# A change to a kernel

A Trainium2 kernel in Tile. Each change is traced through the code before it is run; then its result is given, and at the end why.

## The inputs

The reference program's inputs, by name, type and shape:

~~~text
x: float32 [6250, 256]
src: int32 [100000]
dst: int32 [100000]
L0_gnn_Wq: float32 [256, 256]
L0_gnn_bq: float32 [256]
L0_gnn_Wk: float32 [256, 256]
L0_gnn_bk: float32 [256]
L0_gnn_Wv: float32 [256, 256]
L0_gnn_bv: float32 [256]
L0_gnn_Wo: float32 [256, 256]
L0_gnn_bo: float32 [256]
L0_gnn_W1: float32 [256, 512]
L0_gnn_b1: float32 [512]
L0_gnn_W2: float32 [512, 256]
L0_gnn_b2: float32 [256]
L0_gnn_bn1_g: float32 [256]
L0_gnn_bn1_b: float32 [256]
L0_gnn_bn2_g: float32 [256]
L0_gnn_bn2_b: float32 [256]
L1_gnn_w1: float32 [256, 512]
L1_gnn_b1: float32 [512]
L1_gnn_eps1: float32 []
L1_gnn_w2: float32 [512, 512]
L1_gnn_b2: float32 [512]
L1_gnn_eps2: float32 []
L1_gnn_w3: float32 [512, 256]
L1_gnn_b3: float32 [256]
L1_gnn_eps3: float32 []
~~~

## The kernel

This version passes the check below. Parts that the changes do not touch are left out, as marked.

~~~python
import math
from contextlib import ExitStack
from functools import partial
from types import SimpleNamespace
import concourse.bass as bass
import concourse.tile as tile
from concourse import mybir
from concourse._compat import with_exitstack
FT = mybir.dt.float32
BF = mybir.dt.bfloat16
I32 = mybir.dt.int32
AF = mybir.ActivationFunctionType
OP = mybir.AluOpType
AX = mybir.AxisListType
EN = mybir.EngineType
PSUM = bass.MemoryType.PSUM
DRAM = bass.MemoryType.DRAM
P = 128
NN = 6250
NE = 100000
D = 256
H = 8
C = D // H
BIG = 3.0e38
FB = 125
NFB = 50
# ... lines 27 to 32 stand in the diff
W0 = D + H
SPLIT = 112
DONE = [118 * c - 48 for c in range(NCK)]
PLAN = """
product4:2 s_e:1 flip:1 hot_b0:1 total2:3 add0:2 scan:1 apart0:1 own_v:3 back:1 into_h0:4 add1:2
top:1 lasts:0 att0:3 top0:1 add2:2 top1:1 add3:2 att1:3 top2:1 top3:1 into_h1:4 most:1 statistics:5
store_h:4 add4:2 by_tile:1 add5:2 none:1 largest:1 add6:2 with_own:1 plus_own:1 exponent:1 add7:2
product8:2 apart1:0 turn:3 node0:1 own_w0:1 hot_t0:1 add8:2 node1:1 product12:2 add9:2 node2:1
turned:3 node3:1 own_w1:1 own_s:0 at:1 hot0:0 add10:2 hot1:0 add11:2 add12:2 gathered0:1 add13:2
gathered1:1 add14:2 weight0:1 hot_t1:0 weight1:1 project0:3 weight2:1 weight3:1 project1:3 own_w2:1 exp_ps:1
total0:2 project2:3 total1:2 exp_g:1 product0:1 own_w3:1 project3:3 hot_b1:0
"""
NB = 49
NP = NB * P
LAST = NN - (NB - 1) * P
NT = 784
NEP = NT * P
PADKEY = NP
EP, ER = 112, 7
NCH = 16
UPC = 52
NU = NCH * UPC
NUK = 7
SLOTS = UPC * P
CLAMPED = "block numbers are clamped to the last block on the chip"
GROUPS = [range(g, min(g + 7, NB)) for g in range(0, NB, 7)]
@with_exitstack
def gnn_kernel(ctx: ExitStack, tc: tile.TileContext, a: dict, out: bass.AP):
    nc = tc.nc
    ctx.enter_context(nc.allow_non_contiguous_dma(reason="small loads of columns"))
    const = ctx.enter_context(tc.tile_pool(name="const", bufs=1))
    dram = ctx.enter_context(tc.tile_pool(name="dram", bufs=1, space=DRAM))
    iota = const.tile([P, P], FT, name="iota")
    nc.gpsimd.iota(iota, pattern=[[1, P]], base=0, channel_multiplier=0, allow_small_or_imprecise_dtypes=True)
    iota_p = const.tile([P, 1], FT, name="iota_p")
    nc.gpsimd.iota(iota_p, pattern=[[0, 1]], base=0, channel_multiplier=1, allow_small_or_imprecise_dtypes=True)
    ident = const.tile([P, P], FT, name="ident")
    nc.vector.tensor_scalar(ident, iota, iota_p, None, op0=OP.is_equal)
    ones = const.tile([P, P], FT, name="ones")
    nc.vector.memset(ones, 1.0)
    eps = const.tile([P, 1], FT, name="eps")
    nc.vector.memset(eps, 1e-5)
    def row(pool, name, ap, n):
        t = pool.tile([P, n], FT, name=name)
        nc.sync.dma_start(t, bass.AP(tensor=ap.tensor, offset=ap.offset, ap=[[0, P], [1, n]]))
        return t
    def column(pool, name, ap, n):
        t = pool.tile([P, n], FT, name=name)
        nc.sync.dma_start(t, ap.rearrange("(f p) -> p f", p=P))
        return t
    def weight(pool, name, aps):
        k = aps[0].shape[0] // P
        n = sum(ap.shape[1] for ap in aps)
        t = pool.tile([P, k, n], FT, name=name)
        at = 0
        for ap in aps:
            nc.scalar.dma_start(t[:, :, at : at + ap.shape[1]], ap.rearrange("(k p) n -> p k n", p=P))
            at += ap.shape[1]
        return t
    def halves(engine, to, of):
        for s in (slice(0, SPLIT), slice(SPLIT, FB)):
            engine.dma_start(to(s), of(s))
    def rows_of(ap, b, n=1):
        return ap[b * FB : (b + n) * FB, :].rearrange("(b p) d -> p b d", p=FB)
    def rsqrt(pool, name, var, n, rows=P):
        t = pool.tile([P, n], FT, name=name)
        nc.scalar.activation(t[:rows], var, AF.Sqrt, bias=eps[:rows])
        nc.vector.reciprocal(t[:rows], t[:rows])
        return t
    def layernorm(pool, xs, n):
        mv = pool.tile([P, n, 2], FT, name="ln_mv")
        for k in range(n):
            st = pool.tile([P, 6], FT, name="ln_st")
            nc.vector.bn_stats(st[:FB], xs[k])
            nc.vector.bn_aggr(mv[:FB, k, :], st[:FB])
        r = rsqrt(pool, "ln_r", mv[:FB, :, 1], n, FB)
        m = pool.tile([P, n], FT, name="ln_m")
        nc.vector.scalar_tensor_tensor(m[:FB], mv[:FB, :, 0], -1.0, r[:FB], op0=OP.mult, op1=OP.mult)
        return r, m
    src_t = const.tile([P, NUK * P], I32, name="src_t")
    loc_t = const.tile([P, NUK * P], FT, name="loc_t")
    fst_t = const.tile([P, NUK * P], FT, name="fst_t")
    nodes = const.tile([1, 56], I32, name="nodes")
    def by_chunk(t):
        return t[:, : NCK * CK].rearrange("p (c j) -> p c j", c=NCK)
    src_c, loc_c, lst_c = by_chunk(src_t), by_chunk(loc_t), by_chunk(fst_t)
    loc_d = dram.tile([NCK, CE], BF, name="loc_d")
    fst_d = dram.tile([NCK, CK, P], FT, name="fst_d")
    h_d = dram.tile([P, 2, NN], FT, name="h_d")
    vs_d = dram.tile([NN, W0], FT, name="vs_d")
    x1_d = dram.tile([NN, D], FT, name="x1_d")
    g0_d = dram.tile([NN, D], FT, name="g0_d")
    z_d = dram.tile([NN, 2 * D], FT, name="z_d")
    y_d = dram.tile([NN, D], FT, name="y_d")
    idx = tc.tile_pool(name="idx", bufs=1)
    cp = idx.__enter__()
    idx_ps = tc.tile_pool(name="idx_ps", bufs=1, space=PSUM)
    cps = idx_ps.__enter__()
    def edges(ap, at, rows, n, step=STEP):
        return bass.AP(tensor=ap.tensor, offset=ap.offset + at, ap=[[step, rows], [1, n]])
    def each(ap, at):
        return bass.AP(tensor=ap.tensor, offset=ap.offset + at, ap=[[STEP, 1], [STEP, NCK - 2]])
    def by_two(engine, to, of):
        for s in (slice(0, 48), slice(48, NCK)):
            engine.dma_start(to[s], of[s])
    src, dst = a["src"], a["dst"]
    srow = cp.tile([NCK, CE], I32, name="srow")
    nc.vector.memset(srow[:, :BACK], 0)
    krow = cp.tile([NCK, CE + 2], I32, name="krow")
    nc.vector.memset(krow[:, : BACK + 1], -1)
    nc.vector.memset(krow[:, CE + 1 :], PADKEY)
    at_n = cp.tile([NCK, 1], I32, name="at_n")
    nc.vector.memset(at_n, NN - LASTW)
    for c0, c1 in ((1, 49), (49, NCK - 1)):
        at, n = c0 * STEP, c1 - c0
        nc.scalar.dma_start(srow[c0:c1, :], edges(src, at - BACK, n, CE))
        nc.sync.dma_start(krow[c0:c1, :], edges(dst, at - BACK - 1, n, CE + 2))
        nc.sync.dma_start(at_n[c0:c1, :], edges(dst, at, n, 1))
    nc.scalar.dma_start(srow[0:1, BACK:], edges(src, 0, 1, CE - BACK))
    nc.sync.dma_start(krow[0:1, BACK + 1 :], edges(dst, 0, 1, CE + 1 - BACK))
    nc.scalar.dma_start(srow[NCK - 1 :, :], edges(src, NE - CE, 1, CE))
    nc.sync.dma_start(krow[NCK - 1 :, : CE + 1], edges(dst, NE - CE - 1, 1, CE + 1))
    nc.vector.memset(at_n[0:1, :], 0)
    nc.vector.memset(nodes[:, 0:1], 0)
    nc.vector.memset(nodes[:, NCK - 1 : NCK], NN - LASTW)
    nc.vector.memset(nodes[:, NCK:], NN)
    nc.sync.dma_start(nodes[:, 1 : NCK - 1], each(dst, STEP))
    ahead = cp.tile([1, NCK], I32, name="ahead")
    nc.vector.memset(ahead[:, 0:1], -1)
    nc.sync.dma_start(ahead[:, 1 : NCK - 1], each(dst, STEP - BACK - 1))
    nc.sync.dma_start(ahead[:, NCK - 1 :], edges(dst, NE - CE - 1, 1, 1))
    stop = cp.tile([1, 1], I32, name="stop")
    nc.sync.dma_start(stop, edges(dst, STEP * (NCK - 1), 1, 1))
    line = cp.tile([125, 801], I32, name="line")
# ... lines 167 to 181 left out
    lst = cp.tile([NCK, CK, P], FT, name="lst")
# ... lines 183 to 186 left out
    fst = cp.tile([NCK, CK, P], FT, name="fst")
# ... lines 188 to 192 left out
    for of, to in ((sf, src_c), (loc, loc_c), (lst.rearrange("c j e -> c (j e)"), lst_c)):
        for j0, j1 in ((0, 8), (8, CK)):
# ... lines 195 to 204 left out
    nc.vector.tensor_copy(nodes_f, nodes[:, : NCK + 1])
# ... lines 206 to 217 left out
    nc.vector.tensor_scalar(
        bad[:, 3 * NCK : 3 * NCK + 1], bad[:, 3 * NCK : 3 * NCK + 1], float(NN - LASTW), None, op0=OP.is_lt
    )
    nc.vector.tensor_scalar(
        bad[:, 3 * NCK + 1 :], nodes_f[:, NCK - 2 : NCK - 1], float(NN - P), None, op0=OP.is_gt
# ... lines 223 to 228 left out
    odd_i = cp.tile([1, 1], I32, name="odd_i")
    nc.vector.tensor_copy(odd_i, nodd)
    with (
        tc.tile_pool(name="s0w", bufs=1) as wp,
        tc.tile_pool(name="s0", bufs=2) as sp,
        tc.tile_pool(name="s0_ps", bufs=2, space=PSUM) as pp,
    ):
# ... lines 236 to 238 left out
        for k, name in enumerate(("L0_gnn_bq", "L0_gnn_bk")):
            ap = a[name]
            nc.sync.dma_start(
                b_qk[:, k * D : (k + 1) * D], bass.AP(tensor=ap.tensor, offset=ap.offset, ap=[[0, P], [1, D]])
# ... lines 243 to 276 left out
    flag = nc.values_load(
        odd_i[0:1, 0:1], min_val=0, max_val=NEP, skip_runtime_bounds_check_because="a count of edges and chunks"
# ... lines 279 to 281 left out
    t = SimpleNamespace(**{k: v for k, v in locals().items() if k not in ("t", "ctx")})
# ... lines 283 to 287 left out
def chunked(ctx, tc, a, out, t):
# ... lines 289 to 292 left out
    vs_d, x1_d, g0_d, z_d, y_d = t.vs_d, t.x1_d, t.g0_d, t.z_d, t.y_d
    sizes = [P] * (NCK - 1) + [LASTW]
    def first_nodes():
        got = {}
        def of(c, engine):
            if c in (0, NCK - 1):
                return 0 if c == 0 else NN - LASTW
            if c % 8 == 0 or c == 1:
                c0, c1 = c // 8 * 8, min(c // 8 * 8 + 8, NCK)
                if (engine, c) not in got:
                    _, regs = nc.values_load_multi_w_load_instructions(
                        t.nodes[0:1, c0:c1],
                        engines=[engine],
                        min_val=0,
                        max_val=NN - P,
                        skip_runtime_bounds_check_because="chunks whose rows go past the end take the general path",
                    )
                    got[engine, c] = True
                    got[engine] = regs
            return got[engine][c % 8]
        return of
    def ds(node, c):
        return bass.ds(node, sizes[c])
    def gather(to, table, c, j):
        nc.gpsimd.indirect_dma_start(
            out=to,
            out_offset=None,
            in_=table,
            in_offset=bass.IndirectOffsetOnAxis(ap=src_c[:, c, j : j + 1], axis=0),
        )
# ... lines 323 to 327 left out
    def one_hot(pool, rule, c, **more):
        hot = pool.tile([P, CK, P], FT, name="hot", **more)
        nc.vector.tensor_tensor(
            hot,
            rule[:, None, :P].to_broadcast([P, CK, P]),
            loc_c[:, c, :][:, :, None].to_broadcast([P, CK, P]),
# ... lines 334 to 338 left out
    def by_head(ap):
        return bass.AP(tensor=ap.tensor, offset=ap.offset, ap=[[P, CK], [0, H], [1, P]])
# ... lines 341 to 343 left out
    wp = l0.__enter__()
    h_t = wp.tile([P, 2, NN], FT, name="h_t")
# ... lines 346 to 351 left out
    parts = [(c0, min(512, NN - c0)) for c0 in range(0, NN, 512)]
    stats1 = wp.tile([P, 2, len(parts), 6], FT, name="stats1")
    stats2 = wp.tile([P, 2, len(parts), 6], FT, name="stats2")
    with (
        tc.tile_pool(name="att", bufs=2) as ap,
        tc.tile_pool(name="att_ps", bufs=2, space=PSUM) as pp,
        tc.tile_pool(name="att_rule", bufs=1, space=PSUM) as rp,
    ):
        rule, spare = ruler(rp)
        at_n = spare[:, : CK * 2 * H].rearrange("p (j h) -> p j h", j=CK)
# ... lines 362 to 365 left out
        halves_of = (slice(0, 8), slice(8, CK))
        steps = {}
        def step(f):
            steps[f.__name__] = f
            return f
        def substep(name, f):
            steps[name] = f
        def load(c):
            s = SimpleNamespace(c=c, rows=sizes[c], R=slice(0, sizes[c]))
            s.g = ap.tile([P, CK, W0], FT, name="g", bufs=4)
            for j in range(CK):
                gather(s.g[:, j, :], vs_d, c, j)
            s.fst = ap.tile([CK * H, P], FT, name="fst", bufs=3)
            nc.sync.dma_start(s.fst, by_head(t.fst_d[c]))
            node = first(c, EN.SP)
            s.own = ap.tile([P, W0], FT, name="own", bufs=5)
            nc.sync.dma_start(s.own[s.R], vs_d[ds(node, c), :])
            s.h_own = ap.tile([P, 2, P], FT, name="h_own", bufs=6)
            nc.sync.dma_start(s.h_own[:, :, s.R], t.h_d[:, :, ds(node, c)])
            s.loc_r = ap.tile([P, CE], BF, name="loc_r")
            nc.sync.dma_start(s.loc_r, t.loc_d[c : c + 1, :].to_broadcast([P, CE]))
            s.hot = ap.tile([P, CK, P], FT, name="hot", bufs=3)
            s.hot_b = ap.tile([P, CK, P], BF, name="hot_b")
            s.hot_t = ap.tile([P, CE], BF, name="hot_t")
            s.top = ap.tile([P, CK, H + 1], FT, name="top", bufs=3)
# ... lines 391 to 414 left out
        @step
        def s_e(s):
            s.s_e = ap.tile([P, CK, H], FT, name="s_e")
            nc.scalar.copy(s.s_e, s.g[:, :, D:])
        @step
        def flip(s):
            s.flip = pp.tile([P, P + CK * H], FT, name="flip", bufs=1)
            nc.tensor.transpose(s.flip[: CK * H, :P], s.s_e.rearrange("p j h -> p (j h)"), ident)
        @step
        def scan(s):
            s.up = ap.tile([CK * H, P], FT, name="up")
            nc.vector.tensor_tensor_scan(s.up, s.fst, s.flip[: CK * H, :P], -BIG, OP.add, OP.max)
        @step
        def back(s):
            nc.tensor.transpose(s.flip[:, P:], s.up, ident[: CK * H, : CK * H])
        @step
        def lasts(s):
            nc.scalar.copy(s.top[:, :, H], lst_c[:, s.c, :])
        @step
        def top(s):
            nc.vector.tensor_tensor(
                s.top[:, :, :H],
                s.flip[:, P:].rearrange("p (j h) -> p j h", h=H),
                lst_c[:, s.c, :][:, :, None].to_broadcast([P, CK, H]),
                op=OP.mult,
            )
            s.top3 = ap.tile([P, CK, 3, H + 1], BF, name="top3")
# ... lines 442 to 451 left out
        @step
        def most(s):
            s.most = pp.tile([P, CK, 3, H + 1], FT, name="most", bufs=1)
            for j in range(CK):
# ... lines 456 to 462 left out
        @step
        def own_s(s):
            nc.scalar.copy(s.node[s.R, 0, :], s.own[s.R, D:])
        @step
        def by_tile(s):
# ... lines 468 to 470 left out
            s.by_tile = ap.tile([P, CK, H], FT, name="by_tile")
# ... lines 472 to 474 left out
        @step
        def none(s):
            nc.vector.tensor_tensor(
                s.by_tile[s.R],
                s.by_tile[s.R],
                s.most[s.R, :, 1, H][:, :, None].to_broadcast([s.rows, CK, H]),
                op=OP.add,
            )
        @step
# ... lines 484 to 486 left out
        @step
        def with_own(s):
            nc.vector.tensor_tensor(s.top_s, s.top_s, s.own[s.R, D:], op=OP.max)
        @step
        def plus_own(s):
            nc.vector.tensor_tensor(s.top_s, s.top_s, s.own[s.R, D:], op=OP.add)
        @step
# ... lines 494 to 496 left out
        @step
# ... lines 498 to 500 left out
        @step
        def own_w1(s):
            leaky(s.w_own[s.R])
        @step
        def own_w2(s):
            nc.vector.tensor_tensor(s.w_own[s.R], s.w_own[s.R], s.top_s, op=OP.subtract)
        @step
        def own_w3(s):
            nc.scalar.activation(s.w_own[s.R], s.w_own[s.R], AF.Exp)
        @step
        def at(s):
            s.at_ps = pp.tile([P, 2, 512], FT, name="at_ps", bufs=1)
            s.at_e = s.at_ps[:, :, : 48 * H].rearrange("p q (j k h) -> p q j k h", j=8, k=3)
            for j in range(CK):
# ... lines 515 to 529 left out
        @step
        def weight0(s):
            nc.vector.tensor_tensor(s.s_e, s.s_e, at_n[:, :, :H], op=OP.add)
        @step
        def weight1(s):
            leaky(s.s_e)
        @step
        def weight2(s):
            nc.vector.tensor_tensor(s.s_e, s.s_e, at_n[:, :, H:], op=OP.subtract)
        @step
        def weight3(s):
            nc.vector.tensor_scalar(s.s_e, s.s_e, 0.0, None, op0=OP.min)
        @step
        def exp_ps(s):
            s.w_e = s.at_e[:, :, :, 0, :H]
            for q, js in enumerate(halves_of):
                nc.scalar.activation(s.w_e[:, q, : js.stop - js.start], s.s_e[:, js, :], AF.Exp)
        @step
        def exp_g(s):
            nc.scalar.activation(s.g[:, :, D:], s.s_e, AF.Exp)
        def product(s, j0):
            n = min(4, CK - j0)
# ... lines 552 to 558 left out
        def add_up(s, j):
            if j == 0:
                s.acc = pp.tile([P, W0], FT, name="acc")
            nc.tensor.matmul(s.acc, s.hot[:, j, :], s.g[:, j, :], start=j == 0, stop=j == CK - 1)
        for k in range(2):
            substep(f"gathered{k}", partial(gathered, q=k))
        for k in range(0, CK, 4):
            substep(f"product{k}", partial(product, j0=k))
        for k in range(CK):
            substep(f"add{k}", partial(add_up, j=k))
        @step
# ... lines 570 to 572 left out
        @step
        def total1(s):
            nc.vector.reciprocal(s.total[s.R], s.total[s.R])
        @step
# ... lines 577 to 580 left out
        @step
# ... lines 582 to 584 left out
        @step
# ... lines 586 to 588 left out
        @step
        def att1(s):
            nc.vector.tensor_tensor(s.att[s.R], s.att[s.R], s.own[s.R, :D], op=OP.add)
        @step
# ... lines 593 to 596 left out
        @step
# ... lines 598 to 620 left out
        @step
        def store_h(s):
            nc.scalar.copy(h_t[:, :, ds(first(s.c, EN.Activation), s.c)], s.h_own[:, :, s.R])
        @step
        def statistics(s):
            done = NN if s.c == NCK - 1 else DONE[s.c + 1]
            while todo and sum(parts[todo[0]]) <= done:
                n = todo.pop(0)
# ... lines 629 to 631 left out
        plan = [(name, int(lag)) for name, _, lag in (w.partition(":") for w in PLAN.split())]
        assert len(plan) == len(steps) and {name for name, _ in plan} == set(steps)
        chunks = [load(0), load(1)]
        with tc.manual_schedule(engines={EN.PE, EN.DVE, EN.Activation}):
            for k in range(NCK + max(lag for _, lag in plan)):
                if 0 < k < NCK - 1:
                    chunks.append(load(k + 1))
                for name, lag in plan:
                    if 0 <= k - lag < NCK:
                        steps[name](chunks[k - lag])
    def batchnorm(name, stats):
        g = column(wp, name + "_g", a[f"L0_gnn_{name}_g"], 2)
        b = column(wp, name + "_b", a[f"L0_gnn_{name}_b"], 2)
        mv = wp.tile([P, 2, 2], FT, name=name + "_mv")
        for f in range(2):
            nc.vector.bn_aggr(mv[:, f, :], stats[:, f].rearrange("p c k -> p (c k)"))
        r = t.rsqrt(wp, name + "_r", mv[:, :, 1], 2)
        nc.vector.tensor_tensor(r, r, g, op=OP.mult)
        m = wp.tile([P, 2], FT, name=name + "_m")
        nc.vector.tensor_tensor(m, mv[:, :, 0], r, op=OP.mult)
        nc.vector.tensor_tensor(m, b, m, op=OP.subtract)
        return r, m
    r1, m1 = batchnorm("bn1", stats1)
    with tc.tile_pool(name="s1b", bufs=2) as sp, tc.tile_pool(name="s1b_ps", bufs=4, space=PSUM) as pp:
        for n, (c0, w) in enumerate(parts):
            for f in range(2):
                to = h_t[:, f, c0 : c0 + w]
                nc.vector.tensor_scalar(to, to, r1[:, f : f + 1], m1[:, f : f + 1], op0=OP.mult, op1=OP.add)
            hid = sp.tile([P, 4, 512], FT, name="hid")
            for f in range(4):
                ps = pp.tile([P, 512], FT, name="ps")
                for k in range(2):
                    nc.tensor.matmul(
                        ps[:, :w],
                        w_1[:, k, f * P : (f + 1) * P],
                        h_t[:, k, c0 : c0 + w],
                        start=k == 0,
                        stop=k == 1,
                    )
                nc.scalar.activation(hid[:, f, :w], ps[:, :w], AF.Relu, bias=b_1[:, f : f + 1])
            for f in range(2):
                ps = pp.tile([P, 512], FT, name="ps2")
                for k in range(4):
                    nc.tensor.matmul(
                        ps[:, :w], w_2[:, k, f * P : (f + 1) * P], hid[:, k, :w], start=k == 0, stop=k == 3
                    )
                to = h_t[:, f, c0 : c0 + w]
                nc.vector.scalar_tensor_tensor(to, ps[:, :w], b_2[:, f : f + 1], to, op0=OP.add, op1=OP.add)
                nc.vector.bn_stats(stats2[:, f, n, :], to)
    r2, m2 = batchnorm("bn2", stats2)
    with tc.tile_pool(name="s1c", bufs=2) as sp, tc.tile_pool(name="s1c_ps", bufs=4, space=PSUM) as pp:
        for b0 in range(0, NFB, 5):
            xg = sp.tile([P, 5, D], FT, name="xg", bufs=3)
            halves(nc.sync, lambda s: xg[s], lambda s: rows_of(a["x"], b0, 5)[s])
            for k in range(5):
                b = b0 + k
                hn = sp.tile([P, 2, FB], FT, name="hn")
                tp = pp.tile([P, D], FT, name="tp")
                for f in range(2):
                    nc.scalar.activation(
                        hn[:, f, :],
                        h_t[:, f, b * FB : (b + 1) * FB],
                        AF.Identity,
                        bias=m2[:, f : f + 1],
                        scale=r2[:, f : f + 1],
                    )
                    nc.tensor.transpose(tp[:FB, f * P : (f + 1) * P], hn[:, f, :], ident)
                nc.vector.tensor_tensor(xg[:FB, k, :], xg[:FB, k, :], tp[:FB, :], op=OP.add)
            r, m = t.layernorm(sp, [xg[:FB, k, :] for k in range(5)], 5)
            halves(nc.sync, lambda s: rows_of(x1_d, b0, 5)[s], lambda s: xg[s])
            g0 = sp.tile([P, 5, D], FT, name="g0")
            for k in range(5):
                nc.scalar.activation(
                    g0[:FB, k, :], xg[:FB, k, :], AF.Relu, bias=m[:FB, k : k + 1], scale=r[:FB, k : k + 1]
                )
            halves(nc.scalar, lambda s: rows_of(g0_d, b0, 5)[s], lambda s: g0[s])
    l0.__exit__(None, None, None)
    wp = ctx.enter_context(tc.tile_pool(name="l1w", bufs=1))
    eps1 = wp.tile([P, 3], FT, name="eps1")
    for k in range(3):
        ap = a[f"L1_gnn_eps{k + 1}"]
        nc.sync.dma_start(eps1[:, k : k + 1], bass.AP(tensor=ap.tensor, offset=ap.offset, ap=[[0, P], [1, 1]]))
    nc.vector.tensor_scalar(eps1, eps1, 1.0, None, op0=OP.add)
    g_w1 = weight(wp, "g_w1", [a["L1_gnn_w1"]])
    g_w2 = weight(wp, "g_w2", [a["L1_gnn_w2"]])
    g_w3 = weight(wp, "g_w3", [a["L1_gnn_w3"]])
    g_b1 = column(wp, "g_b1", a["L1_gnn_b1"], 4)
    g_b2 = row(wp, "g_b2", a["L1_gnn_b2"], 2 * D)
    g_b3 = row(wp, "g_b3", a["L1_gnn_b3"], D)
    rule = ruler(ctx.enter_context(tc.tile_pool(name="l1_rule", bufs=1, space=PSUM)))[0]
# ... lines 722 to 735 stand in the diff
            if j in between and work:
                work.pop(0)()
        return ps
    def own_rows(pool, table, c, n, node):
        t = pool.tile([P, n], FT, name="own", bufs=3)
        nc.sync.dma_start(t[: sizes[c]], table[ds(node, c), :])
        return t
    def flip_of(sp, pp, c, own, to):
        R = slice(0, sizes[c])
        def flip():
            n = to.shape[1]
            tp = pp.tile([P, n, P], FT, name="tp")
            for f in range(n):
# ... lines 749 to 756 stand in the diff
            g1 = sp.tile([P, 4, 4 * P], FT, name="g1")
            tt_f = tt.rearrange("p f q n -> p f (q n)")
            def one(f):
                h_ps = pp.tile([P, 4 * P], FT, name="h_ps")
                for k in range(2):
                    nc.tensor.matmul(
                        h_ps[:, :n], g_w1[:, k, f * P : (f + 1) * P], tt_f[:, k, :n], start=k == 0, stop=k == 1
                    )
                nc.scalar.activation(g1[:, f, :n], h_ps[:, :n], AF.Relu, bias=g_b1[:, f : f + 1])
            def two(q):
                c, node = cs[q], nodes[q]
                R = slice(0, sizes[c])
                z_ps = pp.tile([P, 2 * D], FT, name="z_ps", bufs=1)
                for k in range(4):
                    nc.tensor.matmul(
                        z_ps[R], g1[:, k, q * P : q * P + sizes[c]], g_w2[:, k, :], start=k == 0, stop=k == 3
                    )
                z = sp.tile([P, 2 * D], FT, name="z")
                nc.vector.tensor_copy(z[R], z_ps[R])
                nc.sync.dma_start(z_d[ds(node, c), :], z[R])
            return [partial(one, f) for f in range(4)] + [partial(two, q) for q in range(len(cs))]
        for c0 in range(0, NCK, 4):
            cs = list(range(c0, min(c0 + 4, NCK)))
            tt = sp.tile([P, 2, 4, P], FT, name="tt")
            nodes = []
            for q, c in enumerate(cs):
# ... lines 783 to 796 stand in the diff
            def three():
                y_ps = pp.tile([P, D], FT, name="y_ps", bufs=1)
                for k in range(4):
                    nc.tensor.matmul(y_ps[R], tt[:, k, R], g_w3[:, k, :], start=k == 0, stop=k == 3)
                y = sp.tile([P, D], FT, name="y")
                nc.scalar.copy(y[R], y_ps[R])
                nc.sync.dma_start(y_d[ds(node, c), :], y[R])
                x1 = sp.tile([P, D], FT, name="x1")
                nc.sync.dma_start(x1[R], x1_d[ds(node, c), :])
                nc.vector.tensor_tensor(x1[R], x1[R], g_b3[R], op=OP.add)
                nc.vector.scalar_tensor_tensor(
                    base[R, c, :], y[R], eps1[R, 2:3], x1[R], op0=OP.mult, op1=OP.add
                )
            return three
        for c in range(NCK):
# ... lines 812 to 818 stand in the diff
            tt = sp.tile([P, 4, P], FT, name="tt")
# ... lines 820 to 830 stand in the diff
@with_exitstack
def general(ctx, tc, a, out, t):
    nc = tc.nc
    iota, iota_p, ident, ones, eps = t.iota, t.iota_p, t.ident, t.ones, t.eps
    row, column, weight = t.row, t.column, t.weight
    dram = t.dram
    src_a, dst_a = edge_lists(tc, dram, a)
    counting_sort(tc, dram, src_a, dst_a, iota, iota_p, ident)
    def flat(ap):
        return ap.rearrange("(p j) o -> p (j o)", p=EP)
    const = ctx.enter_context(tc.tile_pool(name="gconst", bufs=1))
    src_t, loc_t, fst_t = t.src_t, t.loc_t, t.fst_t
    blk_r = const.tile([1, NUK * P], I32, name="blk_r")
    blk_j = const.tile([1, UPC, NCH], I32, name="blk_j")
    loc_u = dram.tile([NUK * P, P], FT, name="loc_u")
    fst_u = dram.tile([NUK * P, P], FT, name="fst_u")
    edges = dram.tile([NT, 3 * P], FT, name="edges")
    with (
        tc.tile_pool(name="unit", bufs=1) as up,
        tc.tile_pool(name="unit2", bufs=2) as up2,
        tc.tile_pool(name="unit_ps", bufs=1, space=PSUM) as ups,
    ):
        si = up.tile([EP, ER * P], I32, name="si")
        nc.sync.dma_start(si, flat(src_a[0:NEP, :]))
        ki = up.tile([EP, ER * P], I32, name="ki")
        nc.scalar.dma_start(ki, flat(dst_a[1 : NEP + 1, :]))
        pi = up.tile([EP, ER * P], I32, name="pi")
        nc.sync.dma_start(pi, flat(dst_a[0:NEP, :]))
        eg = up.tile([EP, ER, 3, P], FT, name="eg")
        def tiles(t):
            return t.rearrange("p (r e) -> p r e", r=ER)
        nc.vector.tensor_copy(eg[:, :, 0, :], tiles(si))
        nc.vector.tensor_copy(eg[:, :, 1, :], tiles(ki))
        nc.vector.tensor_tensor(eg[:, :, 2, :], tiles(ki), tiles(pi), op=OP.not_equal)
        nc.sync.dma_start(edges.rearrange("(p r) k -> p r k", p=EP), eg.rearrange("p r k e -> p r (k e)"))
        kf = up.tile([EP, ER * P], FT, name="kf")
        nc.vector.tensor_copy(kf, ki)
        cnt = up.tile([P, NB], FT, name="cnt")
        nc.vector.memset(cnt, 0.0)
        junk = up.tile([EP, ER * P], FT, name="junk")
        for b in range(1, NB):
            nc.vector.tensor_scalar(
                junk, kf, float(b * P), None, op0=OP.is_lt, op1=OP.add, accum_out=cnt[:EP, b : b + 1]
            )
        begin_ps = ups.tile([P, NB], FT, name="begin_ps")
        nc.tensor.matmul(begin_ps, ones, cnt, start=True, stop=True)
        begin = up.tile([P, NB + 1], FT, name="begin")
        nc.vector.tensor_copy(begin[:, :NB], begin_ps)
        nc.vector.memset(begin[:, NB:], float(NE))
        lo_i = up.tile([P, NB + 1], I32, name="lo_i")
        nc.vector.tensor_copy(lo_i, begin)
        hi_i = up.tile([P, NB + 1], I32, name="hi_i")
        nc.vector.tensor_scalar(hi_i, begin, float(P - 1), None, op0=OP.add)
        nc.vector.tensor_scalar(lo_i, lo_i, 7, None, op0=OP.arith_shift_right)
        nc.vector.tensor_scalar(hi_i, hi_i, 7, None, op0=OP.arith_shift_right)
        lo = up.tile([P, NB], FT, name="lo")
        nc.vector.tensor_copy(lo, lo_i[:, :NB])
        hi = up.tile([P, NB], FT, name="hi")
        nc.vector.tensor_copy(hi, hi_i[:, 1:])
        some = up.tile([P, NB], FT, name="some")
        nc.vector.tensor_tensor(some, begin[:, 1:], begin[:, :NB], op=OP.is_gt)
        num = up.tile([P, NB], FT, name="num")
        nc.vector.tensor_tensor(num, hi, lo, op=OP.subtract)
        nc.vector.tensor_tensor(num, num, some, op=OP.mult)
        zero = up.tile([P, NB], FT, name="zero")
        nc.vector.memset(zero, 0.0)
        uend = up.tile([P, NB], FT, name="uend")
        nc.vector.tensor_tensor_scan(uend, num, zero, 0.0, OP.add, OP.add)
        shift = up.tile([P, NB], FT, name="shift")
        nc.vector.tensor_tensor(shift, lo, uend, op=OP.subtract)
        nc.vector.tensor_tensor(shift, shift, num, op=OP.add)
        u_col = up.tile([P, NUK], FT, name="u_col")
        nc.gpsimd.iota(
            u_col, pattern=[[P, NUK]], base=0, channel_multiplier=1, allow_small_or_imprecise_dtypes=True
        )
        sel = up.tile([P, NUK, NB], FT, name="sel")
        u_b = u_col[:, :, None].to_broadcast([P, NUK, NB])
        nc.vector.tensor_tensor(sel, uend[:, None, :].to_broadcast([P, NUK, NB]), u_b, op=OP.is_le)
        blk = up.tile([P, NUK], FT, name="blk")
        nc.vector.tensor_reduce(blk, sel, AX.X, OP.add)
# ... lines 911 to 924 left out
        til_i = up.tile([P, NUK], I32, name="til_i")
# ... lines 926 to 928 left out
        nc.vector.tensor_scalar(off, blk, float(P), None, op0=OP.mult)
        for k in range(NUK):
            g = up2.tile([P, 3, P], FT, name="eg_u")
            nc.gpsimd.indirect_dma_start(
# ... lines 933 to 935 left out
                in_offset=bass.IndirectOffsetOnAxis(ap=til_i[:, k : k + 1], axis=0),
# ... lines 937 to 951 left out
    def load_blocks(engine, ap):
        _, got = nc.values_load_multi_w_load_instructions(
            ap, engines=[engine], min_val=0, max_val=NB - 1, skip_runtime_bounds_check_because=CLAMPED
# ... lines 955 to 984 left out
    g0_d = dram.tile([NP, D], FT, name="g0_d")
    g1_d = dram.tile([NP, 2 * D], FT, name="g1_d")
    y_d = dram.tile([NP, D], FT, name="y_d")
# ... lines 988 to 991 left out
    with (
        tc.tile_pool(name="s0w", bufs=1) as wp,
        tc.tile_pool(name="s0", bufs=2) as sp,
        tc.tile_pool(name="s0_ps", bufs=2, space=PSUM) as pp,
    ):
# ... lines 997 to 999 left out
        for k, name in enumerate(("L0_gnn_bq", "L0_gnn_bk")):
            ap = a[name]
            nc.sync.dma_start(
                b_qk[:, k * D : (k + 1) * D], bass.AP(tensor=ap.tensor, offset=ap.offset, ap=[[0, P], [1, D]])
            )
        b_v = row(wp, "b_v", a["L0_gnn_bv"], D)
        for group in GROUPS:
# ... lines 1007 to 1009 left out
            for k, i in enumerate(group):
# ... lines 1011 to 1035 left out
    with tc.tile_pool(name="p0", bufs=1) as p0, tc.tile_pool(name="p0_ps", bufs=2, space=PSUM) as pp:
# ... lines 1037 to 1041 left out
        with tc.tile_pool(name="p0g", bufs=2) as gp:
            for j4 in range(UPC // 4):
                src_ps = pp.tile([P, 4, P], FT, name="src_ps")
                dst_ps = pp.tile([P, 4, P], FT, name="dst_ps")
                for q in range(4):
                    j = j4 * 4 + q
                    sg = gp.tile([P, NCH, H], FT, name="sg", bufs=3)
                    for c in range(NCH):
                        u = c * UPC + j
                        nc.gpsimd.indirect_dma_start(
# ... lines 1052 to 1054 left out
                            in_offset=bass.IndirectOffsetOnAxis(ap=src_t[:, u : u + 1], axis=0),
# ... lines 1056 to 1058 left out
                    for half in range(2):
                        c8 = half * 8
                        hot = gp.tile([P, 8, P], FT, name="hot")
                        nc.sync.dma_start(hot, loc_rows[j : j + 1, c8 : c8 + 8, :].to_broadcast([P, 8, P]))
                        nc.vector.tensor_scalar(hot, hot, iota_p, None, op0=OP.is_equal)
                        blocks = load_blocks(EN.PE, blk_j[0:1, j, c8 : c8 + 8])
                        for c in range(8):
                            nc.tensor.matmul(
                                ed_ps[:, c8 + c, :],
                                hot[:, c, :],
                                s_sb[:, bass.ds(blocks[c], 1), :].rearrange("p o h -> p (o h)"),
# ... lines 1070 to 1079 left out
        for back in (False, True):
            for c in range(NCH):
                at = fst_u.rearrange("u e -> (u e)")[c * SLOTS + back : (c + 1) * SLOTS + back]
                (nc.sync, nc.scalar)[c % 2].dma_start(
                    aux[c * H : (c + 1) * H, :], at.rearrange("(o n) -> o n", o=1).to_broadcast([H, SLOTS])
# ... lines 1085 to 1117 left out
    def aggregate(table, acc, n, width, weights=None):
        with (
            tc.tile_pool(name="agg", bufs=3) as gp,
            tc.tile_pool(name="agg_ps", bufs=4, space=PSUM) as pp,
        ):
            for u in range(NU):
                if u % 8 == 0:
                    blocks = load_blocks(EN.DVE, blk_r[0:1, u : u + 8])
                g = gp.tile([P, n], FT, name="g", bufs=6)
                nc.gpsimd.indirect_dma_start(
                    out=g,
                    out_offset=None,
                    in_=table,
                    in_offset=bass.IndirectOffsetOnAxis(ap=src_t[:, u : u + 1], axis=0),
                )
                hot = gp.tile([P, P], FT, name="hot")
                nc.vector.tensor_scalar(hot, iota, loc_t[:, u : u + 1], None, op0=OP.is_equal)
                if weights is not None:
# ... lines 1136 to 1144 left out
                ps = pp.tile([P, width], FT, name="ps")
                nc.tensor.matmul(ps, hot, g, start=True, stop=True)
                into = acc[:, bass.ds(blocks[u % 8], 1), :width].rearrange("p o d -> p (o d)")
                nc.vector.tensor_tensor(into, into, ps, op=OP.add)
# ... lines 1149 to 1155 left out
    wp = l0w.__enter__()
# ... lines 1157 to 1162 left out
    chunks = [(c0, min(512, NN - c0)) for c0 in range(0, NN, 512)]
    def blocks_of(c0, w):
        return [(i, i * P - c0, min(P, NN - i * P)) for i in range(c0 // P, -(-(c0 + w) // P))]
# ... lines 1166 to 1179 left out
    with tc.tile_pool(name="s1a", bufs=3) as sp, tc.tile_pool(name="s1a_ps", bufs=2, space=PSUM) as pp:
# ... lines 1181 to 1189 left out
        for n, (c0, w) in enumerate(chunks):
            att_t = sp.tile([P, 2, 512], FT, name="att_t", bufs=2)
            for i, at, rows in blocks_of(c0, w):
# ... lines 1193 to 1211 left out
                nc.scalar.copy(att_t[:, :, at : at + rows], tp[:, :, :rows])
            for f in range(2):
                ps = pp.tile([P, 512], FT, name="ps")
                for k in range(2):
                    nc.tensor.matmul(
                        ps[:, :w], w_o[:, k, f * P : (f + 1) * P], att_t[:, k, :w], start=k == 0, stop=k == 1
                    )
                to = h_t[:, f, c0 : c0 + w]
                nc.vector.scalar_tensor_tensor(to, ps[:, :w], b_o[:, f : f + 1], to, op0=OP.add, op1=OP.add)
# ... lines 1221 to 1225 left out
    for k in range(3):
        ap = a[f"L1_gnn_eps{k + 1}"]
        nc.sync.dma_start(eps1[:, k : k + 1], bass.AP(tensor=ap.tensor, offset=ap.offset, ap=[[0, P], [1, 1]]))
    nc.vector.tensor_scalar(eps1, eps1, 1.0, None, op0=OP.add)
    r1, m1 = batchnorm("bn1", stats1)
    with tc.tile_pool(name="s1b", bufs=2) as sp, tc.tile_pool(name="s1b_ps", bufs=3, space=PSUM) as pp:
        for n, (c0, w) in enumerate(chunks):
# ... lines 1233 to 1236 left out
            for f in range(4):
                ps = pp.tile([P, 512], FT, name="ps")
                for k in range(2):
                    nc.tensor.matmul(
                        ps[:, :w],
# ... lines 1242 to 1246 left out
                nc.scalar.activation(hid[:, f, :w], ps[:, :w], AF.Relu, bias=b_1[:, f : f + 1])
            for f in range(2):
                ps = pp.tile([P, 512], FT, name="ps2")
                for k in range(4):
                    nc.tensor.matmul(
                        ps[:, :w], w_2[:, k, f * P : (f + 1) * P], hid[:, k, :w], start=k == 0, stop=k == 3
                    )
                to = h_t[:, f, c0 : c0 + w]
                nc.vector.scalar_tensor_tensor(to, ps[:, :w], b_2[:, f : f + 1], to, op0=OP.add, op1=OP.add)
                nc.vector.bn_stats(stats2[:, f, n, :], to)
    r2, m2 = batchnorm("bn2", stats2)
    with tc.tile_pool(name="s1c", bufs=2) as sp, tc.tile_pool(name="s1c_ps", bufs=3, space=PSUM) as pp:
        for group in GROUPS:
            xg = sp.tile([P, 7, D], FT, name="xg")
            load_x(xg, group)
            for k, i in enumerate(group):
                rows = min(P, NN - i * P)
# ... lines 1264 to 1277 left out
            for k, i in enumerate(group):
# ... lines 1279 to 1281 left out
                nc.scalar.dma_start(g0_d[i * P : (i + 1) * P, :], g0)
    l0w.__exit__(None, None, None)
    l0.__exit__(None, None, None)
    wp = ctx.enter_context(tc.tile_pool(name="l1w", bufs=1))
# ... lines 1286 to 1291 left out
    aggregate(g0_d, acc, D, D)
    with tc.tile_pool(name="s2", bufs=3) as sp, tc.tile_pool(name="s2_ps", bufs=3, space=PSUM) as pp:
        for i in range(NB):
# ... lines 1295 to 1299 left out
            ps = pp.tile([P, 2 * D], FT, name="ps")
            for f in range(2):
                nc.tensor.matmul(ps, tt[:, f, :], g_w1[:, f, :], start=f == 0, stop=f == 1)
            g1 = sp.tile([P, 2 * D], FT, name="g1")
            nc.vector.tensor_tensor(g1, ps, g_b1, op=OP.add)
# ... lines 1305 to 1308 left out
    with tc.tile_pool(name="s3", bufs=2) as sp, tc.tile_pool(name="s3_ps", bufs=2, space=PSUM) as pp:
        for b0 in range(0, NB, 4):
# ... lines 1311 to 1318 left out
            for f in range(4):
                ps = pp.tile([P, 4, P], FT, name="ps")
                for k in range(4):
                    nc.tensor.matmul(
                        ps[:, :nb, :],
# ... lines 1324 to 1328 left out
                nc.scalar.activation(g2[:, f, :nb, :], ps[:, :nb, :], AF.Relu, bias=g_b2[:, f : f + 1])
            for q in range(nb):
# ... lines 1331 to 1336 left out
                nc.sync.dma_start(y_d[i * P : (i + 1) * P, :], y)
# ... lines 1338 to 1343 left out
    aggregate(y_d, acc, D, D)
    for n, group in enumerate(GROUPS):
# ... lines 1346 to 1351 left out
def segment_scan(tc, pool, psum, ident):
    nc = tc.nc
    def carry_in(starts, last, back):
# ... lines 1355 to 1359 left out
        tp = psum.tile([1, 2, P], FT, name="ed_ps")
# ... lines 1361 to 1381 left out
        cp = psum.tile([P, 1], FT, name="ed_ps")
# ... lines 1383 to 1387 left out
def edge_lists(tc, dram, a):
    nc = tc.nc
    src_a = dram.tile([NEP, 1], I32, name="src_a")
    dst_a = dram.tile([NEP + 1, 1], I32, name="dst_a")
    with tc.tile_pool(name="lists", bufs=1) as sp:
        npad = NEP - NE
        padk = sp.tile([1, npad], I32, name="padk")
        nc.vector.memset(padk, PADKEY)
        pads = sp.tile([1, npad], I32, name="pads")
        nc.vector.memset(pads, 0)
        before = sp.tile([1, 1], I32, name="before")
        nc.vector.memset(before, -1)
        keys, srcs = dst_a[1 : NE + 1, :], src_a[0:NE, :]
        nc.scalar.dma_start(keys.rearrange("(p j) o -> p (j o)", p=16), a["dst"].rearrange("(p j) -> p j", p=16))
        nc.sync.dma_start(srcs.rearrange("(p j) o -> p (j o)", p=16), a["src"].rearrange("(p j) -> p j", p=16))
        nc.sync.dma_start(dst_a[NE + 1 :, :].rearrange("(p j) o -> p (j o)", p=1), padk)
        nc.sync.dma_start(dst_a[0:1, :], before)
        nc.scalar.dma_start(src_a[NE:, :].rearrange("(p j) o -> p (j o)", p=1), pads)
    return src_a, dst_a
def counting_sort(tc, dram, src_a, dst_a, iota, iota_p, ident):
    nc = tc.nc
    NK = NB + 1
    src_b = dram.tile([NEP, 1], I32, name="src_b")
    dst_b = dram.tile([NEP, 1], I32, name="dst_b")
    with (
        tc.tile_pool(name="sort1", bufs=1) as sp,
        tc.tile_pool(name="sort_ps", bufs=1, space=PSUM) as pp,
    ):
# ... lines 1416 to 1421 left out
        def one_hot(k):
            part = sp.tile([P, 2], I32, name="part")
# ... lines 1424 to 1432 left out
        def add_counts(high, low):
            ps = pp.tile([NK, P], FT, name="count_ps")
            nc.tensor.matmul(ps, high, low, start=True, stop=True)
            nc.vector.tensor_tensor(count, count, ps, op=OP.add)
        keys = dst_a[1 : NEP + 1, :]
        with tc.For_i(0, NEP, P) as at:
            k = sp.tile([P, 1], I32, name="k")
            nc.sync.dma_start(k, keys[bass.ds(at, P), :])
# ... lines 1441 to 1452 left out
        with tc.For_i(0, NEP, P) as at:
            k = sp.tile([P, 1], I32, name="k")
            nc.sync.dma_start(k, keys[bass.ds(at, P), :])
            s = sp.tile([P, 1], I32, name="s")
            nc.scalar.dma_start(s, src_a[bass.ds(at, P), :])
# ... lines 1458 to 1462 left out
            same = sp.tile([P, P], FT, name="same")
# ... lines 1464 to 1476 left out
            pos_i = sp.tile([P, 1], I32, name="pos_i")
            nc.vector.tensor_copy(pos_i, pos)
            for t, to in ((s, src_b), (k, dst_b)):
                nc.gpsimd.indirect_dma_start(
                    out=to,
                    out_offset=bass.IndirectOffsetOnAxis(ap=pos_i, axis=0),
# ... lines 1483 to 1492 left out
_INS = ["x", "src", "dst"]
# ... lines 1494 to 1496 left out
def kernel(**inputs):
# ... lines 1498 to 1508 left out
    out = nc.dram_tensor("out_0_dram", (NN, D), FT, kind="ExternalOutput").ap()
# ... lines 1510 to 1513 left out
~~~

## The check

Each version is built for the chip and then run in the instruction-level simulator with its race detector on. The run must end, and the outputs must be finite and agree with the reference within bounds. A version can fail by a data race, a semaphore race, a deadlock, NaN or inf, wrong values, a read of memory that it has not written, or a refusal by the build. The simulator fills memory that was never written with NaN and refuses most reads of bytes that still belong to an earlier tile. Tile gives a tile its slot at its first write; tiles of one tag take their slots in the order in which the code first writes them, while other ready work may be reordered; a deadlock over slots is found when the kernel is built.

## Change 1, to the kernel above

~~~diff
--- before.py
+++ after.py
@@ -27,6 +27,7 @@
 NCK = 53
 CK = 15
 CE = CK * P
+FAR = {EN.Activation: range(3, NCK - 1, 4), EN.SP: range(5, NCK - 1, 4)}
 STEP = 1891
 BACK = 29
 LASTW = 112
@@ -722,14 +723,56 @@
     hots = []
     between = (2, 4, 5, 6, 7, 8, 10, 11, 12, 13)
     base = wp.tile([P, NCK, D], FT, name="base")
-    def neighbours(pool, psum, table, c, n, bufs, hots, work):
+    far_src = {}
+    for engine, cs in FAR.items():
+        t_src = wp.tile([1, len(cs), P], I32, name=f"far_src_{engine.name}")
+        ap = a["src"]
+        nc.sync.dma_start(
+            t_src,
+            bass.AP(
+                tensor=ap.tensor,
+                offset=ap.offset + cs[0] * STEP - BACK + (CK - 1) * P,
+                ap=[[NE, 1], [STEP * cs.step, len(cs)], [1, P]],
+            ),
+        )
+        far_src[engine] = t_src
+    def far_rows(engine, pool, table, n):
+        done = {}
+        queue = {EN.Activation: nc.scalar, EN.SP: nc.sync}[engine]
+        def steps():
+            for k, c in enumerate(FAR[engine]):
+                while c - 4 > at[0]:
+                    yield
+                t_rows = pool.tile([P, n], FT, name=f"far_{engine.name}")
+                done[c] = t_rows
+                for e in range(P):
+                    if e % 8 == 0:
+                        _, regs = nc.values_load_multi_w_load_instructions(
+                            far_src[engine][0:1, k, e : e + 8],
+                            engines=[engine],
+                            min_val=0,
+                            max_val=NN - 1,
+                            skip_runtime_bounds_check_because="sources are nodes",
+                            bass_reorder=False,
+                        )
+                    queue.dma_start(t_rows[e : e + 1, :], table[bass.ds(regs[e % 8], 1), :])
+                    yield
+        at = [-1]
+        return done, at, steps()
+    def neighbours(pool, psum, table, c, n, bufs, hots, work, far):
         if c == 0:
             hots.append(one_hot(pool, rule, 0))
         hot = hots.pop()
         ps = psum.tile([P, n], FT, name="sum")
         for j in range(CK):
-            g = pool.tile([P, n], FT, name="g", bufs=bufs)
-            gather(g, table, c, j)
+            for done, at, steps in far:
+                at[0] = c
+                for _ in range(2 if j % 3 else 3):
+                    next(steps, None)
+            g = next((done.pop(c) for done, _, _ in far if j == CK - 1 and c in done), None)
+            if g is None:
+                g = pool.tile([P, n], FT, name="g", bufs=bufs)
+                gather(g, table, c, j)
             nc.tensor.matmul(ps, hot[:, j, :], g, start=j == 0, stop=j == CK - 1)
             if j == 9 and c + 1 < NCK:
                 hots.append(one_hot(pool, rule, c + 1))
@@ -749,8 +792,13 @@
                 nc.tensor.transpose(tp[:, f, R], own[R, f * P : (f + 1) * P], ident[R, R])
             nc.scalar.copy(to[:, :, R], tp[:, :, R])
         return flip
-    with tc.tile_pool(name="s2", bufs=2) as sp, tc.tile_pool(name="s2_ps", bufs=2, space=PSUM) as pp:
+    with (
+        tc.tile_pool(name="s2", bufs=2) as sp,
+        tc.tile_pool(name="s2_ps", bufs=2, space=PSUM) as pp,
+        tc.manual_schedule(engines=set(FAR)),
+    ):
         first = first_nodes()
+        far = [far_rows(engine, sp, g0_d, D) for engine in FAR]
         work = []
         def layer12(cs, tt, nodes):
             n = sum(sizes[c] for c in cs)
@@ -783,14 +831,19 @@
                 R = slice(0, sizes[c])
                 nodes.append(first(c, EN.SP))
                 own = own_rows(sp, g0_d, c, D, nodes[q])
-                ps = neighbours(sp, pp, g0_d, c, D, 40, hots, work)
+                ps = neighbours(sp, pp, g0_d, c, D, 40, hots, work, far)
                 nc.vector.scalar_tensor_tensor(own[R], own[R], eps1[R, 0:1], ps[R], op0=OP.mult, op1=OP.add)
                 work.append(flip_of(sp, pp, c, own, tt[:, :, q]))
             work += layer12(cs, tt, nodes)
         for f in work:
             f()
-    with tc.tile_pool(name="s3", bufs=2) as sp, tc.tile_pool(name="s3_ps", bufs=2, space=PSUM) as pp:
+    with (
+        tc.tile_pool(name="s3", bufs=2) as sp,
+        tc.tile_pool(name="s3_ps", bufs=2, space=PSUM) as pp,
+        tc.manual_schedule(engines=set(FAR)),
+    ):
         first = first_nodes()
+        far = [far_rows(engine, sp, z_d, 2 * D) for engine in FAR]
         work = []
         def layer3(c, tt, node):
             R = slice(0, sizes[c])
@@ -812,7 +865,7 @@
             R = slice(0, sizes[c])
             node = first(c, EN.SP)
             own = own_rows(sp, z_d, c, 2 * D, node)
-            ps = neighbours(sp, pp, z_d, c, 2 * D, 24, hots, work)
+            ps = neighbours(sp, pp, z_d, c, 2 * D, 24, hots, work, far)
             nc.vector.scalar_tensor_tensor(own[R], own[R], eps1[R, 1:2], ps[R], op0=OP.mult, op1=OP.add)
             nc.vector.tensor_tensor(own[R], own[R], g_b2[R], op=OP.add)
             nc.scalar.activation(own[R], own[R], AF.Relu)
@@ -820,11 +873,16 @@
             work += [flip_of(sp, pp, c, own, tt), layer3(c, tt, node)]
         for f in work:
             f()
-    with tc.tile_pool(name="s4", bufs=2) as sp, tc.tile_pool(name="s4_ps", bufs=2, space=PSUM) as pp:
+    with (
+        tc.tile_pool(name="s4", bufs=2) as sp,
+        tc.tile_pool(name="s4_ps", bufs=2, space=PSUM) as pp,
+        tc.manual_schedule(engines=set(FAR)),
+    ):
         first = first_nodes()
+        far = [far_rows(engine, sp, y_d, D) for engine in FAR]
         for c in range(NCK):
             R = slice(0, sizes[c])
-            ps = neighbours(sp, pp, y_d, c, D, 40, hots, [])
+            ps = neighbours(sp, pp, y_d, c, D, 40, hots, [], far)
             o = sp.tile([P, D], FT, name="o", bufs=3)
             nc.vector.tensor_tensor(o[R], ps[R], base[R, c, :], op=OP.add)
             nc.sync.dma_start(out[ds(first(c, EN.SP), c), :], o[R])
~~~

### Trace

**Step 1. Hunks in order.**
- Hunk 1 adds `FAR`: Activation chunks 3,7,…,51 (13 of them) and SP chunks 5,9,…,49 (12).
- Hunk 2a adds two I32 tiles in `wp` (bufs=1), `far_src_<engine>`, shapes [1,13,128] and [1,12,128], loaded from `a["src"]`.
- Hunk 2b adds the generator `far_rows`: tiles `far_<engine>` [P,n] in the stage's pool (bufs=2), filled by 128 one-row DMAs with register row numbers.
- Hunk 2c: `neighbours` advances the generators and, at j=14 of a FAR chunk, uses the far tile in place of a gathered `g`.
- Hunks 3 to 6: stages s2, s3 and s4 run Activation and SP under `manual_schedule`, and pass `far` over `g0_d`, `z_d` and `y_d`. No PSUM tile is altered.

**Step 2. Are names and tags sound?** `EN` is bound before `FAR`. In `far_rows`, `at = [-1]` is bound before `steps()` is created, so its body finds it. Do both source tiles, written through one Python variable `t_src` in a bufs=1 pool, share a slot? `row` makes `g_b2` and `g_b3` through one variable `t` in the same `wp`, with both read in s3, so the tag follows `name=`. The two far names differ by engine. `engine.name` and the keyword `bass_reorder=False` are builder interfaces with no printed earlier use; nothing printed decides them either way.

**Step 3. Do the far indices name the edges of tile j=14?** The old list for chunks 1 to 51 comes from `edges(src, at - BACK, n, CE)`, with row c starting at c·1891−29. Tile 14 begins 1792 further on. The new offset is `cs[0] * STEP - BACK + (CK - 1) * P`, stepped by `STEP * cs.step` = 7564.
- Chunk 3: 5673−29+1792 = 7436; the old start gives 5644+1792 = 7436.
- Chunk 27 (k=6): 7436+6·7564 = 52820; old 51057−29+1792 = 52820.
- Chunk 51 (k=12): 7436+90768 = 98204, last element 98331, below 100000.
- SP chunk 5: 9455−29+1792 = 11218; chunk 49 (k=11): 11218+83204 = 94422; old 92659+1763 = 94422.

Which partition takes element 14·128+e? `lst.rearrange("c j e -> c (j e)")` goes through the same transfer as `sf`, and its e is the partition, matching `t_rows[e : e + 1, :]`. The body of that transfer is left out. Chunks 0 and 52, whose windows differ, are in neither range.

**Step 4. Are all 128 rows issued before the matmul takes the tile?** `done[c]` is set before row 0, so `c in done` alone proves nothing and the count must. Each chunk makes 3 calls at five values of j and 2 at ten: 35.
- Activation chunk 3: `while c - 4 > at[0]` is −1 > 0, false. Call 1 issues row 0 and call 128 issues row 127. Chunk 3 covers calls 106–140, and call 128 falls at j=9. The pop is at j=14, after the three-or-two calls of that j. Complete.
- Call 129 (also j=9, at=3) starts chunk 7, which ends at call 256; chunk 7 covers 246–280. Complete.
- Chunk 11 starts at call 257, ends at 384, before its own first call 386.
- Chunk 15: call 385 lies in chunk 10, where 11 > 10 yields; it starts at 386 and ends at 513, with its deadline at 560. From here each starts on the first call of c−4.
- Chunk 51 starts with chunk 47 and takes 128 of the 175 calls to the end of 51.
- SP chunk 5 yields through calls 1–35, runs 36–163, deadline 210. Chunk 9 starts at 176, runs to 303, deadline 350. Chunk 49 follows the same steady pattern.

The partial tile cannot be popped: every tile is whole, and `done.pop` is reached once per FAR chunk.

**Step 5. Slots of the far tags.** With bufs=2: tile 3 is read last at chunk 3 j=14; tile 7 takes the second slot at chunk 3 j=9; tile 11 first writes at call 257, chunk 7, after tile 3's only reader in code order. Later, tile c+4 first writes at the start of chunk c, with tile c live and tile c−4 already read. Never more than two are live, and no first write precedes in code order the reader whose release it needs.

**Step 6. Can fixed order on ACT and SP close a cycle?** In s2, after chunk 3 `work` holds one flip, four `one` and four `two`, 9 items, against 10 places in `between`; chunk 4 drains them. `own` (bufs=3) of chunk c is read last in c+1 at j=2, and its slot is wanted at c+3. `z` and `g1` are consumed within their own steps or before the next group of four. In s3 two items follow each chunk and drain in the next; `tt` and `own` free in time. `hot` c+1 is written at j=9 while c is in use and c−1 is finished: two slots. Every dependence points backwards in the code, so in-order ACT and SP have a valid order alongside PE, DVE and Pool. The tag order of `g` is untouched; it merely skips one tile.

**Step 7. Data order on the row DMAs.** The first row DMA waits for the slot's old reader; the other 127 come from the same queue, and the Trainium skill's page DMA: Bandwidth & Descriptors says semaphore waits happen on the issuing sequencer, so they stay behind it. That page also says completion is not FIFO per issuing engine; the matmul needs all 128 rows landed. All rows are writes to one tracked tile, and the matmul reads the whole of it, so its dependence covers each write. `g0_d`, `z_d` and `y_d` are written in full code-wise before the stage whose far reads touch them; s2 writes `z_d` and reads `g0_d`, s3 writes `y_d` and reads `z_d`. No table is read while written.

**Step 8. Register use.** Rows e to e+7 use `regs[e % 8]`, reloaded at e=0,8,…,120, before use. SP also holds `first` groups of eight: chunks 4–7's numbers are still used by `two` in chunk 8, after the reload. That makes about 24 live values. Each call returns fresh values in code that already relies on this (`nodes[q]` across a reload); fixed engine order keeps the far loads from piling up. The register limit is not printed.

**Step 9. Operands and space.** A one-row DMA from DRAM to one SBUF partition by HWDGE is plain, FT to FT; the dynamic `bass.ds` source matches `own_rows`. The far tile is an FT [P,n] matmul operand like `g`. `wp` grows by 6656+6144 B. In s2, `wp` is about 86.5 KB, the stage about 92 KB and visible constants about 12.5 KB: near 191 KB against about 212,800 B. s3's stage is about 87 KB. Neither is near the limit.

**Step 10. Weighing.** No certain fault was met. The riskiest new access is the j=14 matmul reading a tile registered in `done` before it is filled; `for _ in range(2 if j % 3 else 3)` closes it, giving 35 calls a chunk and 128 rows within four chunks. What remains is unseen builder behaviour: the manual order with SP, register pressure, the many small DMAs. The forecast is that the version will pass, with a build refusal or deadlock as the likeliest alternatives.

Verdict before the run: it passes the check (chance of passing: 77 in 100).

### Result

The version passed the check. It also gave the right result on a Trainium2 chip.

## Why change 1 passed

A near version deadlocked:

~~~text
DeadlockException: Deadlock detected!
Tile far_src_63974 (needed by I-63975, InstDMACopy from kernel.py::730) is waiting for a slot of tag 'far_src' (without tag= or offset=, a tile's tag is its name) of pool 'l1w' (bufs=1); all of that tag's slots are held by far_src_63972.
Tile hot_65343 (needed by I-65344, InstTensorTensor from kernel.py::331) is waiting for a slot of tag 'hot' (without tag= or offset=, a tile's tag is its name) of pool 's2' (bufs=2); all of that tag's slots are held by hot_64722, hot_65031.
[cut]
~~~

From that version to this one:

~~~diff
--- before.py
+++ after.py
@@ -726,5 +726,5 @@
     far_src = {}
     for engine, cs in FAR.items():
-        t_src = wp.tile([1, len(cs), P], I32, name="far_src")
+        t_src = wp.tile([1, len(cs), P], I32, name=f"far_src_{engine.name}")
         ap = a["src"]
         nc.sync.dma_start(
@@ -744,5 +744,5 @@
                 while c - 4 > at[0]:
                     yield
-                t_rows = pool.tile([P, n], FT, name="far")
+                t_rows = pool.tile([P, n], FT, name=f"far_{engine.name}")
                 done[c] = t_rows
                 for e in range(P):
~~~

Two small tiles are made by one line in a loop: `t_src = wp.tile([1, len(cs), P], I32, name=f"far_src_{engine.name}")`. The pool `l1w` has `bufs=1`, and both tiles stay in use to the end: `far_rows` reads `far_src[engine][0:1, k, e : e + 8]` in `s2`, `s3` and `s4`. The rule comes from the message: without `tag=` or `offset=`, a tile's tag is its name, and a tag has only `bufs` slots. With the engine in the name, each tile has its own tag and its own slot.

The near version wrote `name="far_src"`. The second tile, `far_src_63974`, then waited for the one slot, held by `far_src_63972`. That slot could be free only after the first tile's last read in `s4`, which comes after rows of SP in `s2` that need the second tile. The wait on `hot_65343` is likely a consequence.

The rows themselves are also complete in time. `for _ in range(2 if j % 3 else 3)` gives 35 calls a chunk: chunk 3's last row is call 128, at j=9, before its matmul at j=14. SP's chunk 5 ends at call 163, with its deadline at 210. Element starts agree as well: 7436 for chunk 3 and 94422 for chunk 49, equal to the old windows of tile 14.

The trace in hindsight. The forecast was right. Step 2 decided it: "The two far names differ by engine", with the tag following `name=`, is exactly what the near version lacked, though step 10 ranked the filling of the rows as the riskier place. Step 2 left `bass_reorder=False` and `engine.name` open, and step 8 the register limit; the build accepts all three. Step 3 leaned on a left-out transfer for the partition order, and the correct output supports that reading. The chip run, not the simulator pass, shows the right result there.

To carry over. When a change makes tiles in a loop in a pool with `bufs=1`, without `tag=` or `offset=`, and keeps them all in a dictionary for later stages, check that each trip gives its tile a name, and so a tag, of its own, or that the tag has `bufs` slots for all of them.
